# A change to a kernel

A Trainium2 kernel in raw Bass. Each change is traced through the code before it is run; then its result is given, and at the end why.

## The inputs

From the reference program:

~~~python
kernel_name = 'mk_sandwich_d2_jaxref_r8_e1aa6a'
~~~

The reference program's inputs, by name, type and shape:

~~~text
L0_attn_x: float32 [2, 1024, 512]
L0_attn_w_q: float32 [512, 512]
L0_attn_w_k: float32 [512, 512]
L0_attn_w_v: float32 [512, 512]
L0_attn_w_o: float32 [512, 512]
L0_ffn_gate_w: int32 [1376, 512]
L0_ffn_gate_s: float32 [1376, 1]
L0_ffn_up_w: int32 [1376, 512]
L0_ffn_up_s: float32 [1376, 1]
L0_ffn_down_w: int32 [512, 1376]
L0_ffn_down_s: float32 [512, 1]
L1_attn_Wqkv: float32 [512, 544]
L1_attn_Wo: float32 [512, 512]
L1_ffn_W: float32 [512, 512]
L1_ffn_b: float32 [512]
L1_ffn_A: float32 [8, 512, 16]
L1_ffn_B: float32 [8, 16, 512]
L1_ffn_p_scores: float32 [8]
~~~

## The kernel

This version passes the check below. Parts that the changes do not touch are left out, as marked.

~~~python
import itertools
from contextlib import ExitStack
import numpy as np
import concourse.bass as bass
from concourse import mybir
F32 = mybir.dt.float32
F32R = mybir.dt.float32r
BF16 = mybir.dt.bfloat16
I32 = mybir.dt.int32
ALU = mybir.AluOpType
ACT = mybir.ActivationFunctionType
AX = mybir.AxisListType
P = 128
BATCH, SEQ, D = 2, 1024, 512
TOK = BATCH * SEQ
NT = TOK // P
DC = D // P
BLK = 512
NB = TOK // BLK
TB = BLK // P
HEADS, HD = 32, 16
GH = 4
NG = HEADS // GH
ITS = BATCH * NG
HALF = 512
KT = SEQ // P
QT = HALF // P
SCALE = HD ** -0.5
FF = 1376
FT = -(-FF // P)
FLAST = FF - (FT - 1) * P
LN_EPS = 1e-5
ER = 128
# ... lines 34 to 38 left out
SHIFT = 2
SIDE = 64
SIDES = P // SIDE
GS = GH // SIDES
# ... lines 43 to 48 left out
    for kt in range(KT):
# ... lines 50 to 55 left out
def split_product(pe, out, left, right, start, stop):
    pe.matmul(out, left[0], right[0], start=start, stop=False)
    pe.matmul(out, left[0], right[1], start=False, stop=False)
    return pe.matmul(out, left[1], right[0], start=False, stop=stop)
class Norm:
    def __init__(self, sb, ps, sems, tag, buffers=2, blocks=2):
        self.x = sb(f"x{tag}", [P, blocks, TB, D], F32)
        self.xn = sb(f"xn{tag}", [P, TB, D], F32)
        self.high = sb(f"xhT{tag}", [P, buffers, DC, BLK], F32R)
        self.low = sb(f"xlT{tag}", [P, buffers, DC, BLK], F32R)
        self.buffers, self.blocks = buffers, blocks
        self.stats = sb(f"stats{tag}", [P, TB, 6], F32)
        self.mv = sb(f"mv{tag}", [P, TB, 2], F32)
        self.rstd = sb(f"rstd{tag}", [P, TB], F32)
        self.tp = ps(f"tp{tag}", [P, 2, DC, P], F32)
        self.loaded = sems("x_loaded")
        self.summed, self.meaned, self.padded, self.rooted, self.inverted, self.normed = (
            sems(n) for n in ("ln_stats", "ln_mean", "ln_var_eps", "ln_root", "ln_rstd", "ln_out"))
        self.turned, self.high_out, self.ready = sems("xn_turned"), sems("xhT_ready"), sems("xT_ready")
    def parts(self, nb, c, cols=slice(0, BLK)):
        b = nb % self.buffers
        return self.high[:, b, c, cols], self.low[:, b, c, cols]
def load_block(sp, n, x, nb, free=None):
# ... lines 79 to 108 left out
def norm_turn(pe, n, ident, nb, tiles=range(TB)):
# ... lines 110 to 117 left out
def norm_high(act, n, nb, tiles=range(TB)):
# ... lines 119 to 123 left out
def norm_low(dve, n, nb, tiles=range(TB)):
    for i in tiles:
        t = TB * nb + i
        dve.wait_ge(n.high_out, t + 1)
        cols = slice(i * P, (i + 1) * P)
        dve.tensor_tensor(n.low[:, nb % n.buffers, :, cols], n.tp[:, i % 2, :, :],
                          n.high[:, nb % n.buffers, :, cols].bitcast(F32), ALU.subtract).then_inc(n.ready, 1)
class Weights:
    def __init__(self, sb, sems, tag, aps):
        self.raw, self.high, self.low, self.order = {}, {}, {}, list(aps)
        self.aps = aps
        self.chunks = {k: ap.shape[0] // P for k, ap in aps.items()}
        self.loaded = {k: sems(f"{k}_loaded") for k in aps}
        self.high_out, self.ready = sems("weights_high"), sems("weights_ready")
        for k, ap in aps.items():
            shape = [P, ap.shape[0] // P, ap.shape[1]]
            self.raw[k] = sb(f"{k}_raw{tag}", shape, F32)
            self.high[k], self.low[k] = (sb(f"{k}_{x}{tag}", shape, F32R) for x in ("high", "low"))
    def load(self, sp):
        for k, ap in self.aps.items():
            sp.dma_start(self.raw[k][:, :, :], ap.rearrange("(c p) e -> p c e", p=P)).then_inc(self.loaded[k], 16)
    def split_high(self, act, keys):
        for k in keys:
            act.wait_ge(self.loaded[k], 16)
            for c in range(self.chunks[k]):
                act.activation(self.high[k][:, c, :], self.raw[k][:, c, :], ACT.Copy).then_inc(self.high_out, 1)
    def split_low(self, dve, keys):
        for k in keys:
            for c in range(self.chunks[k]):
# ... lines 153 to 190 stand in the diff
        sp.wait_ge(r.stored, 16 * nb)
    sp.dma_start(out[BLK * nb:BLK * (nb + 1), :].rearrange("(t p) d -> p t d", p=P), n.x[:, nb % n.blocks, :, :]
                 ).then_inc(r.stored, 16)
def store_last(sp, r, n, out):
    nb = NB - 1
    sp.wait_ge(r.stored, 16 * nb)
    for i in range(TB):
        sp.wait_ge(r.added, TB * nb + i + 1)
        sp.dma_start(out[BLK * nb + P * i:BLK * nb + P * (i + 1), :], n.x[:, nb % n.blocks, i, :]).then_inc(r.stored, 16)
    sp.wait_ge(r.stored, 16 * (nb + TB))
class BlockResidual:
    def __init__(self, sb, sems, tag, buffers=1):
        self.y = sb(f"y{tag}", [P, buffers, TB, D], F32)
        self.stats = sb(f"ystats{tag}", [P, TB, 6], F32)
        self.mv = sb(f"ymv{tag}", [P, TB, 2], F32)
        self.rstd = sb(f"yrstd{tag}", [P, TB], F32)
        self.buffers = buffers
        self.summed, self.meaned, self.padded, self.rooted, self.inverted, self.normed, self.added = (
            sems(n) for n in ("y_stats", "y_mean", "y_var_eps", "y_root", "y_rstd", "y_normed", "x_added"))
        self.stored = sems("x_stored")
    def tile(self, nb, i):
        return self.y[:, nb % self.buffers, i, :]
def block_residual_stats(dve, r, nb, y_ready):
    for i in range(TB):
        y_ready(i)
        dve.bn_stats(r.stats[:, i, :], r.tile(nb, i)).then_inc(r.summed, 1)
# ... lines 217 to 236 left out
def project(nc, sb, ps, sems, tag, x, ident, w_aps, outputs, constants=(), copies=()):
# ... lines 238 to 243 left out
    parts = sb(f"parts{tag}", [P, ns, 2, BLK], F32R)
    turned_v = outputs[vs[0]][4]
    vrows = slice(outputs[vs[0]][2], P)
# ... lines 247 to 252 left out
    made = sems("product_made")
    hi_out, low_out = sems("part0_ready"), sems("parts_ready")
    v_out, const_loaded, copied = sems("v_ready"), sems("constants_loaded"), sems("copies_made")
    stored = [sems(f"stored{i}") for i in range(3)]
# ... lines 257 to 264 left out
    with nc.Block() as block:
        @block.sync
        def _(sp):
            load_block(sp, n, x, 0)
            for dst, src in constants:
                sp.dma_start(dst, src).then_inc(const_loaded, 16)
            w.load(sp)
            load_block(sp, n, x, 1)
            def store(nb, first):
                for u, o in enumerate(outputs):
                    if u in splits:
                        s = splits.index(u)
                        sp.wait_ge(low_out, nb * ns + s + 1)
                        src = parts[o[3]:o[3] + o[4], s, :, :].bitcast(F32)
                    else:
                        s = vs.index(u)
                        sp.wait_ge(v_out, nb * nv + s + 1)
                        src = vout[:, :, :] if o[4] else vout[:, s, :].rearrange("p (g c) -> p g c", g=NG)
                    if not (first and u < 3):
                        sp.wait_ge(*(stores(u - 3, nb) if u >= 3 else stores(n_out + u - 3, nb - 1)))
                    sp.dma_start(o[-1](nb, s), src).then_inc(stored[u % 3], 16)
            for nb in range(NB):
                if nb + 2 < NB:
                    load_block(sp, n, x, nb + 2, (n.normed, TB * (nb + 1)))
                store(nb, nb == 0)
            for u in range(n_out - 3, n_out):
                sp.wait_ge(*stores(u, NB - 1))
# ... lines 292 to 314 left out
        def _(pool):
            for dst, src in copies:
                pool.dma_start(dst, src).then_inc(copied, 16)
            if copies:
                pool.wait_ge(copied, 16 * len(copies))
# ... lines 320 to 352 left out
        def _(pe):
            def products(nb, us, first):
                for u in us:
# ... lines 356 to 364 left out
                    if o[4] and u in vs:
                        pe.wait_ge(vt_out, nb + 1)
                        for t in range(TB):
                            ins = pe.transpose(bank[:, t * vwide:(t + 1) * vwide], vt[vrows, t * P:(t + 1) * P],
                                               ident[vrows, vrows])
                    elif u in splits:
                        for c in range(DC):
                            ins = split_product(pe, bank, w.parts(o[1], c, slice(o[2], o[2] + P)), n.parts(nb, c),
                                                c == 0, c == DC - 1)
                    else:
                        t = vs.index(u)
                        for c in range(DC):
                            ins = split_product(pe, bank, n.parts(nb, c, slice(t * P, (t + 1) * P)),
                                                w.parts(o[1], c, slice(o[2], o[2] + o[3])), c == 0, c == DC - 1)
                    ins.then_inc(made, 1)
            if constants:
                pe.wait_ge(const_loaded, 16 * len(constants))
            norm_turn(pe, n, ident, 0)
            for nb in range(NB):
                pe.wait_ge(n.ready, TB * (nb + 1))
                products(nb, range(0, 4), nb == 0)
# ... lines 386 to 398 stand in the diff
    vone = sb(f"v_ones{tag}", [P, 2, KT, vh, 2 * HD], F32)
    probs = sb(f"probs{tag}", [P, ring * GH, HALF], F32)
    maxes = sb(f"maxes{tag}", [P, 2, GH * QT], F32)
    junk = sb(f"junk{tag}", [P, JUNK, SEQ], BF16) if causal else None
    mrow = sb(f"mrow{tag}", [GH * QT, P], F32)
    mparts = sb(f"mparts{tag}", [GH * QT, SHIFT, P], F32R)
# ... lines 405 to 410 stand in the diff
    m_high, m_parts, m_rows = sems("max_high"), sems("max_parts_ready"), sems("max_rows_ready")
    pv_done, o_out = sems("probs_used"), sems("o_copied")
    def side(h):
        return SIDE * (h // GS)
    def key_width(half, qt):
        return (half * QT + qt + 1) * P if causal else SEQ
    TURNS = 2 * ITS
    UNITS = GH * QT
# ... lines 419 to 422 left out
    def plan_units():
# ... lines 424 to 427 left out
        at = [[] for _ in steps]
        before = []
# ... lines 430 to 433 left out
    before, units_at = plan_units()
    slot_of, slot_before = [], []
    holder, at = {}, 0
# ... lines 437 to 448 left out
        _, _, _, first, diagonal = steps[i]
# ... lines 450 to 483 left out
    for i in range(len(steps)):
        takes += [("exp", i, h) for h in heads_of(i)]
        takes += [("max", t, 0) for t in turn_after.get(i, ())]
    where = {take: n for n, take in enumerate(takes)}
# ... lines 488 to 493 stand in the diff
            for u in sides:
                for r, (a, b) in enumerate(zip(Q_PARTS, K_PARTS)):
                    dst = slice(SIDE * u + HD * r, SIDE * u + HD * r + HD)
                    engine.dma_start(qst[dst, buf, :, :, :].bitcast(F32), qparts(a, it, u)).then_inc(stacks, 16)
                    engine.dma_start(kst[dst, buf, :, :].bitcast(F32), kparts(b, it, u)).then_inc(stacks, 16)
                if causal:
                    engine.dma_start(qst[SIDE * u + MAIN:SIDE * u + top, buf, :, :, :].bitcast(F32),
                                     bias_q(it, u)).then_inc(stacks, 16)
        @block.sync
        def _(sp):
            def load_v(it):
                sp.dma_start(vload[:, :, :, :].rearrange("p k h d -> p k (h d)"), vrows(it)).then_inc(v_in, 16)
            def max_rows(t):
                it, half = divmod(t, 2)
                if t:
                    sp.wait_ge(m_rows, n_rows * t)
                for p, made in enumerate((m_high, m_parts)):
                    sp.wait_ge(made, t + 1)
                    for u in range(SIDES):
# ... lines 513 to 534 stand in the diff
                pool.wait_ge(v_in, 16 * (it + 1))
                if it >= 2:
                    pool.wait_ge(pv_done, first_of[2 * (it - 1)])
                pool.tensor_copy(vone[:, it % 2, :, :, 0:HD], vload[:, :, :, :]).then_inc(v_set, 1)
            def split_max(t):
                pool.wait_ge(m_high, t + 1)
# ... lines 541 to 546 stand in the diff
                    [rows - MAIN, 3 * kh, SEQ])).then_inc(fixed, 16)
            pool.memset(vone[:, :, :, :, :], 1.0).then_inc(v_set, 1)
            pool.wait_ge(v_set, 1)
# ... lines 550 to 560 stand in the diff
                n = where["max", t, 0]
                act.wait_ge(st_made, n + 1)
                if t:
                    act.wait_ge(m_rows, n_rows * t)
                turned = st_ps[0:UNITS, n % n_st, 0:P]
                act.activation(mparts[:, 0, :], turned, ACT.Copy, scale=-1.0).then_inc(m_high, 1)
                act.activation(mrow[:, :], turned, ACT.Copy, scale=-1.0).then_inc(st_used, 1)
            def exps(i):
                first = steps[i][3]
                order = heads_of(i)
                for h in order:
                    n = where["exp", i, h]
                    act.wait_ge(st_made, n + 1)
                    if h == order[0] and i >= ring:
                        act.wait_ge(pv_done, i - ring + 1)
                    act.activation(probs[:, (i % ring) * GH + h, first:HALF], st_ps[:, n % n_st, first:HALF],
# ... lines 577 to 583 stand in the diff
            for i, (it, half, kt, *_) in enumerate(steps):
                exps(i)
                if causal and kt == 0 and i:
                    copy_o(2 * it + half - 1)
                for t in turn_after.get(i, ()):
# ... lines 589 to 594 stand in the diff
                t, qt, h = units[n]
                width = key_width(t % 2, qt)
                if n % UNITS == 0 and t >= 2:
# ... lines 598 to 601 left out
                if causal:
                    if n >= JUNK and n % (JUNK // 2) == 0:
                        dve.wait_ge(maxed, n - JUNK // 2)
                    dve.tensor_tensor_reduce(junk[:, n % JUNK, 0:width], scores, ramp[:, SEQ - width:SEQ], 1.0, LOWEST, ALU.add,
                                             ALU.max, out).then_inc(maxed, 1)
                else:
# ... lines 608 to 623 stand in the diff
                t, qt, h = units[n]
                it, half = divmod(t, 2)
                a, b = row_parts(t, qt)[part]
# ... lines 627 to 630 left out
                at = slice(side(h), side(h) + top)
                ins = pe.matmul(s_ps[:, slot_of[n] + part, 0:b - a], qst[at, it % 3, half, h % GS, qt * P:(qt + 1) * P],
                                kst[at, it % 3, h % kh, a:b], start=True, stop=True)
                if part == len(row_parts(t, qt)) - 1:
                    ins.then_inc(scored, 1)
            def key_scores(i, h):
                it, half, kt, first, diagonal = steps[i]
                n = where["exp", i, h]
                if n >= n_st:
                    pe.wait_ge(st_used, n - n_st + 1)
                at = slice(side(h), side(h) + rows)
                ins = pe.matmul(st_ps[:, n % n_st, first:HALF], kst[at, it % 3, h % kh, kt * P:(kt + 1) * P],
                                qst[at, it % 3, half, h % GS, first:HALF], start=True, stop=not diagonal)
                if not diagonal:
                    ins.then_inc(st_made, 1)
            def mask_keys(i, h, a):
                n, first = where["exp", i, h], steps[i][3]
                at = slice(side(h), side(h) + SIDE)
# ... lines 649 to 660 left out
            def values(i):
# ... lines 662 to 665 left out
                if kt == 0 and t:
                    pe.wait_ge(o_out, t)
                pe.wait_ge(st_used, max(exps_of[i]) + 1)
                for h in range(GH):
                    ins = pe.matmul(o_ps[32 * h:32 * h + 32, first:HALF], vone[:, it % 2, kt, h % vh, :],
                                    probs[:, (i % ring) * GH + h, first:HALF], start=kt == 0, stop=i + 1 == first_of[t + 1])
                ins.then_inc(pv_done, 1)
# ... lines 673 to 678 left out
            for i, (it, half, kt, *_) in enumerate(steps):
                if kt == 0:
                    pe.wait_ge(m_rows, n_rows * (2 * it + half + 1))
# ... lines 682 to 687 left out
                        mask_keys(i, *which)
                if i:
                    values(i - 1)
# ... lines 691 to 815 stand in the diff
    wd = [sb(f"wd_{x_}{tag}", [P, FT, D], F32R) for x_ in ("high", "low")]
    sg = sb(f"sg{tag}", [P, FT], F32)
    su = sb(f"su{tag}", [P, FT], F32)
    ds = sb(f"ds{tag}", [P, D], F32)
    silu = sb(f"silu{tag}", [P, BLK], F32)
# ... lines 821 to 825 left out
    y_ps = ps(f"y_ps{tag}", [P, TB, D], F32)
    s_loaded, w_high, w_low = sems("scales_loaded"), sems("w_high"), sems("w_low")
    g_made, u_made, silu_out, h_out, hh_out, hl_out, y_made, y_scaled = (sems(k) for k in (
# ... lines 829 to 832 left out
    def gate_up_piece(j0, j1):
        cols = slice(j0 * P, min(j1 * P, FF))
# ... lines 835 to 856 left out
        rows, middle, cols = pieces[i][1].shape
        slot = i % 4
# ... lines 859 to 863 left out
        def _(sp):
            load_block(sp, n, x, 0)
            for i, piece in enumerate(pieces):
                if i >= 4:
                    sp.wait_ge(w_low, i - 3)
                sp.dma_start(landing(i), piece[0]).then_inc(landed[i % 4], 16)
                if i == 1:
                    for dst, src in ((sg, gate_s), (su, up_s), (ds, down_s)):
                        sp.dma_start(dst[:, :], src).then_inc(s_loaded, 16)
                if i == 3:
                    load_block(sp, n, x, 1)
            for nb in range(NB - 1):
                store_block(sp, r, n, x_out, nb)
                if nb + 2 < NB:
                    load_block(sp, n, x, nb + 2, (r.stored, 16 * (nb + 1)))
            store_last(sp, r, n, x_out)
        @block.gpsimd
        def _(pool):
            for nb in range(NB):
                block_residual_add(pool, r, n, nb)
        @block.scalar
        def _(act):
            def high(which):
                for i in which:
                    act.wait_ge(landed[i % 4], 16 * (i // 4 + 1))
                    act.activation(pieces[i][1], landing(i), ACT.Copy).then_inc(w_high, 1)
# ... lines 890 to 920 left out
            def low(which):
                for i in which:
                    dve.wait_ge(w_high, i + 1)
                    dve.tensor_tensor(pieces[i][2], landing(i), pieces[i][1].bitcast(F32),
                                      ALU.subtract).then_inc(w_low, 1)
# ... lines 926 to 1002 left out
def adapter_ffn(nc, sb, ps, sems, tag, x, out, ident, w_ap, b_ap, a_ap, bm_ap, p_ap):
# ... lines 1004 to 1021 left out
    with nc.Block() as block:
        @block.sync
        def _(sp):
            load_block(sp, n, x, 0)
            w.load(sp)
            sp.dma_start(bias[:, :], b_ap).then_inc(c_loaded, 16)
            sp.dma_start(scores[:, :], p_ap).then_inc(c_loaded, 16)
            load_block(sp, n, x, 1)
            load_block(sp, n, x, 2)
            load_block(sp, n, x, 3)
            for nb in range(NB - 1):
                store_block(sp, r, n, out, nb)
            store_last(sp, r, n, out)
        @block.gpsimd
        def _(pool):
            for nb in range(NB):
                block_residual_add(pool, r, n, nb)
# ... lines 1039 to 1133 left out
        def _(pe):
            norm_turn(pe, n, ident, 0)
            for nb in range(NB):
                pe.wait_ge(n.ready, TB * (nb + 1))
                if nb:
                    pe.wait_ge(u_scaled, nb)
                else:
                    pe.wait_ge(w.ready, w.count("a"))
                for c in range(DC):
                    ins = split_product(pe, u_ps[:, :], w.parts("a", c, slice(0, ER)), n.parts(nb, c),
                                        c == 0, c == DC - 1)
                ins.then_inc(u_made, 1)
                if nb == 0:
                    pe.wait_ge(w.ready, w.count("bm"))
                for i in range(TB):
                    t = TB * nb + i
                    cols = slice(i * P, (i + 1) * P)
                    if t >= 2:
                        pe.wait_ge(z_out, t - 1)
                    for c in range(DC):
                        ins = split_product(pe, z_ps[:, t % 2, :], n.parts(nb, c, cols),
                                            w.parts("w", c, slice(0, D)), c == 0, c == DC - 1)
                    ins.then_inc(z_made, 1)
                    pe.wait_ge(u_out, nb + 1)
                    if t >= 2:
                        pe.wait_ge(m_out, t - 1)
                    split_product(pe, m_ps[:, t % 2, :], (uh[:, nb % 2, cols], ul[:, nb % 2, cols]),
                                  w.parts("bm", 0, slice(0, D)), True, True).then_inc(m_made, 1)
# ... lines 1162 to 1174 stand in the diff
        bias_copy = nc.dram_tensor("bias_copy", (NG, SIDES, ALIBI, 2, GS * HALF), F32, kind="Internal").ap()
        v_rows = [nc.dram_tensor("v_rows0", (ITS, P, KT, GH * HD), F32, kind="Internal").ap(),
                  nc.dram_tensor("v_rows1", (BATCH, P, KT, HD), F32, kind="Internal").ap()]
        def one(i):
            return slice(i, i + 1) if isinstance(i, int) else bass.ds(i, 1)
# ... lines 1180 to 1195 left out
        def phase():
            ctx, mine = ExitStack(), []
            phases[0] += 1
            number = phases[0]
            def sb(name, shape, dt):
                return ctx.enter_context(nc.sbuf_tensor(name, shape, dt))
            def ps(name, shape, dt):
                return ctx.enter_context(nc.psum_tensor(name, shape, dt))
            def sems(name):
                mine.append(nc.alloc_semaphore(f"{name}_{number}"))
                return mine[-1]
            def give_back():
                nc.clear_and_free_semaphores(mine)
                nc.all_engine_barrier()
            ctx.callback(give_back)
            return ctx, sb, ps, sems
        out0 = [("split", "q", j * P, 0, P, SCALE, store_parts(q_parts[0], j)) for j in range(DC)]
        out0 += [("split", "k", j * P, 0, P, 1.0, store_parts(k_parts[0], j)) for j in range(DC)]
        out0 += [("v", "v", 0, D, False, store_v0) for _ in range(TB)]
        kv = HEADS * HD + 2 * HD - P
        out1 = [("split", "qkv", kv, P - 2 * HD, HD, 1.0, store_k1)]
# ... lines 1217 to 1223 stand in the diff
            with ctx:
                if layer == 0:
                    project(nc, sb, ps, sems, "A", xs[0], ident, {"q": w_q, "k": w_k, "v": w_v}, out0, consts, copied)
                else:
# ... lines 1228 to 1238 stand in the diff
                def heads_k(c, it, u):
                    if layer:
                        return k_parts[1][c, one(it // NG)].rearrange("b d (j t) -> (b d) j t", j=1)
                    v = k_parts[0].rearrange("c i (u j d) t -> c i u d j t", u=SIDES, d=HD)
                    return v[c, one(it), u].rearrange("i d j t -> (i d) j t")
                def v_of(it):
                    return v_rows[layer][one(it // NG if layer else it)].rearrange("i p k c -> (i p) k c")
                def bias_q(it, u):
# ... lines 1247 to 1259 stand in the diff
                    gated_ffn(nc, sb, ps, sems, "D", xs[1], xs[2], ident, gate_w, gate_s, up_w, up_s, down_w, down_s)
                else:
                    adapter_ffn(nc, sb, ps, sems, "I", xs[3], xs[4], ident, w1, b1, a1, bm1, p1)
def shape_constants():
# ... lines 1264 to 1266 left out
    def parts(a):
        high = rounded(a)
        return [high, rounded(a.astype(np.float32) - high)]
    later = np.arange(P)[None, :] > np.arange(P)[:, None]
    mask = np.where(later, np.float32(-1e30), np.float32(0))
    ramp = np.zeros((P, SEQ), np.float32)
    ramp[:, SEQ - P:] = mask
    row = np.arange(P) % SIDE
    halves = np.stack([np.eye(P)[SIDE * a + row] for a in range(2)], 1)
    masks = np.stack([mask.T[SIDE * a + row] for a in range(2)], 1)
    bf = np.dtype("bfloat16")
    pos = np.arange(SEQ, dtype=np.float32)
    slopes = (2.0 ** (-0.25 * np.arange(1, HEADS + 1, dtype=np.float64))).astype(np.float32)
    ones = np.ones((HEADS, SEQ), np.float32)
    q_rows = np.stack(parts(slopes[:, None] * ones) + parts(-slopes[:, None] * pos[None, :]))
    k_rows = np.stack([pos, pos] + [np.ones(SEQ, np.float32)] * (2 + SHIFT))
# ... lines 1283 to 1289 stand in the diff
    from concourse.bass_utils import run_bass_kernel_spmd as _run
    a = {k: np.asarray(v) for k, v in inputs.items()}
    def columns(v):
        return np.pad(v.reshape(FF), (0, FT * P - FF)).reshape(FT, P).T
# ... lines 1294 to 1315 left out
~~~

## The check

Each version is built for the chip and then run in the instruction-level simulator with its race detector on. The run must end, and the outputs must be finite and agree with the reference within bounds. A version can fail by a data race, a semaphore race, a deadlock, NaN or inf, wrong values, a read of memory that it has not written, or a refusal by the build. The simulator fills memory that was never written with NaN and refuses most reads of bytes that still belong to an earlier tile.

## Change 1, to the kernel above

~~~diff
--- before.py
+++ after.py
@@ -153,38 +153,18 @@
                 dve.wait_ge(self.high_out, self.count(k) - self.chunks[k] + c + 1)
                 dve.tensor_tensor(self.low[k][:, c, :], self.raw[k][:, c, :], self.high[k][:, c, :].bitcast(F32),
                                   ALU.subtract).then_inc(self.ready, 1)
+    def split_piece(self, pool, i):
+        k = self.order[0]
+        if i == 0:
+            pool.wait_ge(self.loaded[k], 16)
+        pool.tensor_copy(self.high[k][:, i, :], self.raw[k][:, i, :]).then_inc(self.high_out, 1)
+        pool.wait_ge(self.high_out, i + 1)
+        pool.tensor_tensor(self.low[k][:, i, :], self.raw[k][:, i, :], self.high[k][:, i, :].bitcast(F32),
+                           ALU.subtract).then_inc(self.ready, 1)
     def count(self, k):
         return sum(self.chunks[o] for o in self.order[:self.order.index(k) + 1])
     def parts(self, k, c, cols):
         return self.high[k][:, c, cols], self.low[k][:, c, cols]
-class Residual:
-    def __init__(self, sb, sems, tag):
-        self.stats = sb(f"ystats{tag}", [P, 6], F32)
-        self.mv = sb(f"ymv{tag}", [P, 2], F32)
-        self.rstd = sb(f"yrstd{tag}", [P, 1], F32)
-        self.yn = sb(f"yn{tag}", [P, 2, D], F32)
-        self.summed, self.meaned, self.padded, self.rooted, self.inverted, self.normed, self.added = (
-            sems(n) for n in ("y_stats", "y_mean", "y_var_eps", "y_root", "y_rstd", "y_normed", "x_added"))
-        self.stored = sems("x_stored")
-def residual_vector(dve, r, y, t):
-    dve.bn_stats(r.stats[:, :], y).then_inc(r.summed, 1)
-    dve.wait_ge(r.summed, t + 1)
-    dve.bn_aggr(r.mv[:, :], r.stats[:, :]).then_inc(r.meaned, 1)
-    dve.wait_ge(r.meaned, t + 1)
-    dve.tensor_scalar(r.mv[:, 1:2], r.mv[:, 1:2], LN_EPS, None, ALU.add).then_inc(r.padded, 1)
-    dve.wait_ge(r.rooted, t + 1)
-    dve.reciprocal(r.rstd[:, :], r.rstd[:, :]).then_inc(r.inverted, 1)
-    dve.wait_ge(r.inverted, t + 1)
-    if t >= 2:
-        dve.wait_ge(r.added, t - 1)
-    dve.tensor_scalar(r.yn[:, t % 2, :], y, r.mv[:, 0:1], r.rstd[:, :], ALU.subtract,
-                      ALU.mult).then_inc(r.normed, 1)
-def residual_root(act, r, t):
-    act.wait_ge(r.padded, t + 1)
-    act.activation(r.rstd[:, :], r.mv[:, 1:2], ACT.Sqrt).then_inc(r.rooted, 1)
-def residual_add(pool, r, x, t):
-    pool.wait_ge(r.normed, t + 1)
-    pool.tensor_tensor(x, x, r.yn[:, t % 2, :], ALU.add).then_inc(r.added, 1)
 def store_block(sp, r, n, out, nb):
     sp.wait_ge(r.added, TB * (nb + 1))
     if nb:
@@ -386,13 +366,13 @@
                 if nb < NB - 1:
                     norm_turn(pe, n, ident, nb + 1)
                 products(nb, range(4, n_out), nb == 0)
-def attention(nc, sb, ps, sems, tag, causal, qparts, kparts, vrows, ot, ident, ramp, halves, masks, fixed_k, bias_q):
+def attention(nc, sb, ps, sems, tag, causal, qparts, kparts, vrows, out, turns, inverses, ident, ramp, halves, masks, fixed_k, bias_q):
     bias_rows = ALIBI if causal else 0
     top = MAIN + bias_rows
     rows = top + SHIFT
     kh = 1 if causal else GS
     vh = 1 if causal else GH
-    ring, n_st = 4, 3
+    ring, n_st = 3, 3
     qst = sb(f"q_stack{tag}", [P, 3, 2, GS, HALF], F32R)
     kst = sb(f"k_stack{tag}", [P, 3, kh, SEQ], F32R)
     vload = sb(f"v_load{tag}", [P, KT, vh, HD], F32)
@@ -405,6 +385,13 @@
     s_ps = ps(f"s_ps{tag}", [P, 4, HALF], F32)
     st_ps = ps(f"st_ps{tag}", [P, n_st, HALF], F32)
     o_ps = ps(f"o_ps{tag}", [P, HALF], F32)
+    ob = sb(f"o_copy{tag}", [P, 3, HALF], F32)
+    packed = sb(f"o_packed{tag}", [P, 4, HALF], F32)
+    inverse = sb(f"o_inverse{tag}", [P, 4, HALF], F32)
+    few = sb(f"o_sums{tag}", [P, 2, GH * HALF // P], F32)
+    fewer = sb(f"o_recip{tag}", [P, 2, GH * HALF // P], F32)
+    o_stored, o_moved, s_moved, inverted = (sems(k) for k in ("o_stored", "o_moved", "sums_moved", "sums_inverted"))
+    i_stored, i_spread, divided = sems("inverses_stored"), sems("inverses_spread"), sems("o_divided")
     stacks, v_in, v_set, fixed = sems("stacks_loaded"), sems("v_loaded"), sems("v_spread"), sems("fixed_rows")
     scored, maxed = sems("row_scores_ready"), sems("row_max_ready")
     st_made, st_used = sems("key_scores_ready"), sems("key_scores_used")
@@ -488,6 +475,11 @@
     exps_of = [[where["exp", i, h] for h in range(GH)] for i in range(len(steps))]
     n_loads = 16 * SIDES * (2 * len(Q_PARTS) + (1 if causal else 0))
     n_rows = 16 * SHIFT * SIDES
+    def place(t):
+        it, half = divmod(t, 2)
+        at = slice(SIDE * (it % 2), SIDE * (it % 2) + SIDE)
+        cols = slice(SEQ * (it // NG) + HALF * half, SEQ * (it // NG) + HALF * half + HALF)
+        return at, it % NG // 2, cols, half + 2 * (it // 2 % 2)
     with nc.Block() as block:
         def load_stacks(engine, it, sides=range(SIDES)):
             buf = it % 3
@@ -513,22 +505,63 @@
                         row = SIDE * u + top + p
                         sp.dma_start(qst[row:row + 1, it % 3, half, :, :].rearrange("r h (q c) -> r (h q) c", c=P).bitcast(F32),
                                      mparts[GS * QT * u:GS * QT * (u + 1), p, :].bitcast(F32)).then_inc(m_rows, 16)
+            def store_turn(t):
+                sp.wait_ge(o_out, t + 1)
+                sp.dma_start(turns[t].rearrange("h s c q -> (h s c) q"), ob[:, t % 3, :]).then_inc(o_stored, 16)
+            def fetch(t):
+                at, _, _, slot = place(t)
+                sp.wait_ge(o_stored, 16 * (t + 1))
+                if t >= 8:
+                    sp.wait_ge(divided, t - 7)
+                sp.dma_start(packed[at, slot, :], turns[t].rearrange("h s c q -> s h c q")[0]).then_inc(o_moved, 16)
+                if t >= 2:
+                    sp.wait_ge(inverted, t - 1)
+                sp.dma_start(few[:, t % 2, :], turns[t].rearrange("h s c q -> s c h q")[1, 0].rearrange(
+                    "h (p c) -> h p c", c=GH * HALF // P)).then_inc(s_moved, 16)
+            def store_inverse(t):
+                sp.wait_ge(inverted, t + 1)
+                sp.dma_start(inverses[t].rearrange("h (p c) -> (h p) c", c=GH * HALF // P), fewer[:, t % 2, :]
+                             ).then_inc(i_stored, 16)
+            def spread_inverse(t):
+                at, _, _, slot = place(t)
+                sp.wait_ge(i_stored, 16 * (t + 1))
+                sp.dma_start(inverse[at, slot, :], inverses[t].rearrange("h (c q) -> h c q", c=1).broadcast_to(
+                    [GH, HD, HALF])).then_inc(i_spread, 16)
+            def after_rows(t):
+                if 0 <= t - 3 < TURNS:
+                    store_turn(t - 3)
+                if 0 <= t - 4 < TURNS:
+                    fetch(t - 4)
+                if 0 <= t - 6 < TURNS:
+                    store_inverse(t - 6)
+                if 0 <= t - 7 < TURNS:
+                    spread_inverse(t - 7)
             load_stacks(sp, 0, range(0, 1))
             load_v(0)
             sp.wait_ge(stacks, n_loads)
             load_stacks(sp, 1)
+            out.w.load(sp)
+            out.load(sp, 0)
+            sp.wait_ge(out.x_loaded, 16)
+            out.load(sp, 1)
             for it in range(ITS):
                 max_rows(2 * it)
                 if it < ITS - 1:
                     sp.wait_ge(v_set, it + 2)
                     load_v(it + 1)
+                after_rows(2 * it)
                 max_rows(2 * it + 1)
+                after_rows(2 * it + 1)
                 if it:
                     sp.wait_ge(st_made, max(exps_of[first_of[2 * it] - 1]) + 1)
                 if it < ITS - 2:
                     sp.wait_ge(stacks, n_loads * (it + 2))
                     load_stacks(sp, it + 2)
+            for t in range(TURNS, TURNS + 7):
+                after_rows(t)
             sp.wait_ge(m_rows, n_rows * TURNS)
+            sp.wait_ge(i_spread, 16 * TURNS)
+            out.sync(sp)
         @block.gpsimd
         def _(pool):
             def spread(it):
@@ -541,6 +574,17 @@
                 pool.wait_ge(st_used, where["max", t, 0] + 1)
                 pool.tensor_tensor(mparts[:, 1, :], mrow[:, :], mparts[:, 0, :].bitcast(F32),
                                    ALU.subtract).then_inc(m_parts, 1)
+            def divide(t):
+                at, chunk, cols, slot = place(t)
+                pool.wait_ge(o_moved, 16 * (t + 1))
+                pool.wait_ge(i_spread, 16 * (t + 1))
+                pool.tensor_tensor(out.on[at, chunk, cols], packed[at, slot, :], inverse[at, slot, :],
+                                   ALU.mult).then_inc(divided, 1)
+            def after_split(t):
+                if t >= 8:
+                    divide(t - 8)
+                if 3 <= t < 3 + out.w.count("wo"):
+                    out.w.split_piece(pool, t - 3)
             for u in range(SIDES):
                 pool.dma_start(kst[SIDE * u + MAIN:SIDE * u + rows, :, :, :].rearrange("r b h t -> r (b h) t"), fixed_k[
                     ALIBI - bias_rows:, :].rearrange("r (b t) -> r b t", b=1).broadcast_to(
@@ -550,11 +594,16 @@
             spread(0)
             for t in early_turns:
                 split_max(t)
+                after_split(t)
             for i, (it, half, kt, *_) in enumerate(steps):
                 for t in turn_after.get(i, ()):
                     split_max(t)
+                    after_split(t)
                 if i - first_of[2 * it] == 1 and it < ITS - 1:
                     spread(it + 1)
+            for t in range(TURNS - 8, TURNS):
+                divide(t)
+            out.gpsimd(pool)
         @block.scalar
         def _(act):
             def take_max(t):
@@ -577,7 +626,9 @@
                                    ACT.Exp).then_inc(st_used, 1)
             def copy_o(t):
                 act.wait_ge(pv_done, first_of[t + 1])
-                act.activation(ot(*divmod(t, 2)), o_ps[:, :], ACT.Copy).then_inc(o_out, 1)
+                if t >= 3:
+                    act.wait_ge(o_stored, 16 * (t - 2))
+                act.activation(ob[:, t % 3, :], o_ps[:, :], ACT.Copy).then_inc(o_out, 1)
             load_stacks(act, 0, range(1, SIDES))
             for t in early_turns:
                 take_max(t)
@@ -589,6 +640,7 @@
                     take_max(t)
             if causal:
                 copy_o(TURNS - 1)
+            out.scalar(act, divided, TURNS // BATCH)
         @block.vector
         def _(dve):
             def maximum(n):
@@ -608,16 +660,28 @@
                     dve.reduce_max(out, scores, AX.X).then_inc(maxed, 1)
             def copy_o(t):
                 dve.wait_ge(pv_done, first_of[t + 1])
-                dve.tensor_copy(ot(*divmod(t, 2)), o_ps[:, :]).then_inc(o_out, 1)
+                if t >= 3:
+                    dve.wait_ge(o_stored, 16 * (t - 2))
+                dve.tensor_copy(ob[:, t % 3, :], o_ps[:, :]).then_inc(o_out, 1)
+            def invert(t):
+                dve.wait_ge(s_moved, 16 * (t + 1))
+                if t >= 2:
+                    dve.wait_ge(i_stored, 16 * (t - 1))
+                dve.reciprocal(fewer[:, t % 2, :], few[:, t % 2, :]).then_inc(inverted, 1)
             for n in before:
                 maximum(n)
             for i, (it, half, kt, *_) in enumerate(steps):
                 for n in units_at[i]:
                     maximum(n)
+                if kt == 1 and 2 * it + half >= 5:
+                    invert(2 * it + half - 5)
                 if not causal and kt == 0 and i:
                     copy_o(2 * it + half - 1)
             if not causal:
                 copy_o(TURNS - 1)
+            for t in range(TURNS - 5, TURNS):
+                invert(t)
+            out.vector(dve, s_ps)
         @block.tensor
         def _(pe):
             def row_scores(n, part):
@@ -691,125 +755,106 @@
                 for t in turn_after.get(i, ()):
                     turn_max(t)
             values(len(steps) - 1)
-def output(nc, sb, ps, sems, tag, x, x_out, ident, ot, wo_ap):
-    w = Weights(sb, sems, tag, {"wo": wo_ap})
-    xt = sb(f"xt{tag}", [P, 2, TB, D], F32)
-    recip = sb(f"recip{tag}", [P, HEADS], F32)
-    on = sb(f"on{tag}", [P, D], F32)
-    onh = sb(f"onhT{tag}", [P, 2, DC, P], F32R)
-    onl = sb(f"onlT{tag}", [P, 2, DC, P], F32R)
-    r = Residual(sb, sems, tag)
-    a_ps = ps(f"a_ps{tag}", [P, 2, NG, P], F32)
-    b_ps = ps(f"b_ps{tag}", [P, 2, DC, P], F32)
-    y_ps = ps(f"y_ps{tag}", [P, 2, D], F32)
-    x_loaded, turned, inverted, scaled = sems("x_loaded"), sems("o_turned"), sems("sums_inverted"), sems("o_scaled")
-    back, high_out, ready, made = sems("o_turned_back"), sems("ohT_ready"), sems("oT_ready"), sems("y_made")
-    with nc.Block() as block:
-        @block.sync
-        def _(sp):
-            w.load(sp)
-            for nb in range(NB + 1):
-                if nb < NB:
-                    if nb:
-                        sp.wait_ge(x_loaded, 16 * nb)
-                    if nb >= 2:
-                        sp.wait_ge(r.stored, 16 * (nb - 1))
-                    sp.dma_start(xt[:, nb % 2, :, :], x[BLK * nb:BLK * (nb + 1), :].rearrange(
-                        "(t p) d -> p t d", p=P)).then_inc(x_loaded, 16)
-                if nb:
-                    sp.wait_ge(r.added, TB * nb)
-                    if nb > 1:
-                        sp.wait_ge(r.stored, 16 * (nb - 1))
-                    sp.dma_start(x_out[BLK * (nb - 1):BLK * nb, :].rearrange("(t p) d -> p t d", p=P),
-                                 xt[:, (nb - 1) % 2, :, :]).then_inc(r.stored, 16)
-            sp.wait_ge(r.stored, 16 * NB)
-        @block.tensor
-        def _(pe):
-            def turn(t):
-                if t >= 2:
-                    pe.wait_ge(scaled, t - 1)
-                for g in range(NG):
-                    ins = pe.transpose(a_ps[:, t % 2, g, :], ot(t // (SEQ // P), g, t % (SEQ // P)), ident[:, :])
-                ins.then_inc(turned, 1)
-            def turn_back(t):
-                pe.wait_ge(scaled, t + 1)
-                if t >= 2:
-                    pe.wait_ge(ready, t - 1)
-                for c in range(DC):
-                    ins = pe.transpose(b_ps[:, t % 2, c, :], on[:, c * P:(c + 1) * P], ident[:, :])
-                ins.then_inc(back, 1)
-            turn(0)
-            turn(1)
-            turn_back(0)
-            for t in range(NT):
-                if t < NT - 2:
-                    turn(t + 2)
-                if t < NT - 1:
-                    turn_back(t + 1)
-                if t == 0:
-                    pe.wait_ge(w.ready, w.count("wo"))
-                pe.wait_ge(ready, t + 1)
-                if t >= 2:
-                    pe.wait_ge(r.normed, t - 1)
-                for c in range(DC):
-                    ins = split_product(pe, y_ps[:, t % 2, :], (onh[:, t % 2, c, :], onl[:, t % 2, c, :]),
-                                        w.parts("wo", c, slice(0, D)), c == 0, c == DC - 1)
-                ins.then_inc(made, 1)
-        @block.vector
-        def _(dve):
-            def scale(t):
-                dve.wait_ge(turned, t + 1)
-                if t:
-                    dve.wait_ge(scaled, t)
-                sums = a_ps[:, t % 2, :, :].rearrange("p g (h c) -> p (g h) c", h=GH)
-                dve.reciprocal(recip[:, :], sums[:, :, HD]).then_inc(inverted, 1)
-                dve.wait_ge(inverted, t + 1)
-                if t:
-                    dve.wait_ge(back, t)
-                dve.tensor_tensor(on[:, :].rearrange("p (h c) -> p h c", c=HD), sums[:, :, 0:HD],
-                                  recip[:, :].rearrange("p (h a) -> p h a", a=1).broadcast_to([P, HEADS, HD]),
-                                  ALU.mult).then_inc(scaled, 1)
-            def low(t):
-                dve.wait_ge(high_out, t + 1)
-                if t >= 2:
-                    dve.wait_ge(made, t - 1)
-                dve.tensor_tensor(onl[:, t % 2, :, :], b_ps[:, t % 2, :, :], onh[:, t % 2, :, :].bitcast(F32),
-                                  ALU.subtract).then_inc(ready, 1)
-            scale(0)
-            w.split_low(dve, w.order)
-            low(0)
-            scale(1)
-            for t in range(NT):
-                if t < NT - 2:
-                    scale(t + 2)
-                if t < NT - 1:
-                    low(t + 1)
-                if t:
-                    dve.wait_ge(made, t)
-                    residual_vector(dve, r, y_ps[:, (t - 1) % 2, :], t - 1)
-            dve.wait_ge(made, NT)
-            residual_vector(dve, r, y_ps[:, (NT - 1) % 2, :], NT - 1)
-        @block.scalar
-        def _(act):
-            def high(t):
-                act.wait_ge(back, t + 1)
-                if t >= 2:
-                    act.wait_ge(made, t - 1)
-                act.activation(onh[:, t % 2, :, :], b_ps[:, t % 2, :, :], ACT.Copy).then_inc(high_out, 1)
-            w.split_high(act, w.order)
-            high(0)
-            for t in range(NT):
-                if t < NT - 1:
-                    high(t + 1)
-                if t:
-                    residual_root(act, r, t - 1)
-            residual_root(act, r, NT - 1)
-        @block.gpsimd
-        def _(pool):
-            for t in range(NT):
-                if t % TB == 0:
-                    pool.wait_ge(x_loaded, 16 * (t // TB + 1))
-                residual_add(pool, r, xt[:, t // TB % 2, t % TB, :], t)
+            out.tensor(pe, s_ps)
+class Output:
+    def __init__(self, sb, sems, tag, x, x_out, wo_ap, power):
+        self.x, self.x_out, self.power = x, x_out, power
+        self.on = sb(f"on{tag}", [P, DC, TOK], F32)
+        self.w = Weights(sb, sems, tag, {"wo": wo_ap})
+        self.xt = sb(f"xt{tag}", [P, 2, TB, D], F32)
+        self.onh = sb(f"onhT{tag}", [P, 3, DC, P], F32R)
+        self.onl = sb(f"onlT{tag}", [P, 3, DC, P], F32R)
+        self.stats = sb(f"ystats{tag}", [P, 2, 6], F32)
+        self.mv = sb(f"ymv{tag}", [P, 2, 2], F32)
+        self.rstd = sb(f"yrstd{tag}", [P, 2], F32)
+        self.yn = sb(f"yn{tag}", [P, 2, D], F32)
+        self.x_loaded, self.high_out, self.ready, self.made = (sems(n) for n in (
+            "x_loaded", "ohT_ready", "oT_ready", "y_made"))
+        self.summed, self.meaned, self.padded, self.rooted, self.normed, self.added, self.stored = (sems(n) for n in (
+            "y_stats", "y_mean", "y_var_eps", "y_rstd", "y_normed", "x_added", "x_stored"))
+    def load(self, sp, nb):
+        sp.dma_start(self.xt[:, nb % 2, :, :], self.x[BLK * nb:BLK * (nb + 1), :].rearrange("(t p) d -> p t d", p=P)
+                     ).then_inc(self.x_loaded, 16)
+    def sync(self, sp):
+        for nb in range(NB):
+            if nb >= 1:
+                sp.wait_ge(self.added, TB * nb)
+                if nb >= 2:
+                    sp.wait_ge(self.stored, 16 * (nb - 1))
+                self.store(sp, nb - 1)
+            if 1 <= nb < NB - 1:
+                sp.wait_ge(self.stored, 16 * nb)
+                sp.wait_ge(self.x_loaded, 16 * (nb + 1))
+                self.load(sp, nb + 1)
+        sp.wait_ge(self.added, TB * NB)
+        sp.wait_ge(self.stored, 16 * (NB - 1))
+        self.store(sp, NB - 1)
+        sp.wait_ge(self.stored, 16 * NB)
+    def store(self, sp, nb):
+        sp.dma_start(self.x_out[BLK * nb:BLK * (nb + 1), :].rearrange("(t p) d -> p t d", p=P), self.xt[:, nb % 2, :, :]
+                     ).then_inc(self.stored, 16)
+    def tensor(self, pe, y_ps):
+        pe.wait_ge(self.w.ready, self.w.count("wo"))
+        for t in range(NT):
+            pe.wait_ge(self.ready, t + 1)
+            if t >= 4:
+                pe.wait_ge(self.normed, t - 3)
+            for c in range(DC):
+                ins = split_product(pe, y_ps[:, t % 4, :], (self.onh[:, t % 3, c, :], self.onl[:, t % 3, c, :]),
+                                    self.w.parts("wo", c, slice(0, D)), c == 0, c == DC - 1)
+            ins.then_inc(self.made, 1)
+    def scalar(self, act, divided, turns):
+        for t in range(NT):
+            if t % (NT // BATCH) == 0:
+                act.wait_ge(divided, turns * (t // (NT // BATCH) + 1))
+            if t >= 3:
+                act.wait_ge(self.made, t - 2)
+            act.activation(self.onh[:, t % 3, :, :], self.on[:, :, t * P:(t + 1) * P], ACT.Copy).then_inc(self.high_out, 1)
+    def vector(self, dve, y_ps):
+        def low(t):
+            dve.wait_ge(self.high_out, t + 1)
+            if t >= 3:
+                dve.wait_ge(self.made, t - 2)
+            dve.tensor_tensor(self.onl[:, t % 3, :, :], self.on[:, :, t * P:(t + 1) * P],
+                              self.onh[:, t % 3, :, :].bitcast(F32), ALU.subtract).then_inc(self.ready, 1)
+        def measure(t):
+            dve.wait_ge(self.made, t + 1)
+            dve.bn_stats(self.stats[:, t % 2, :], y_ps[:, t % 4, :]).then_inc(self.summed, 1)
+            dve.wait_ge(self.summed, t + 1)
+            if t >= 2:
+                dve.wait_ge(self.normed, t - 1)
+            dve.bn_aggr(self.mv[:, t % 2, :], self.stats[:, t % 2, :]).then_inc(self.meaned, 1)
+            dve.wait_ge(self.meaned, t + 1)
+            dve.tensor_scalar(self.mv[:, t % 2, 1:2], self.mv[:, t % 2, 1:2], LN_EPS, None, ALU.add).then_inc(self.padded, 1)
+        def apply(t):
+            dve.wait_ge(self.rooted, t + 1)
+            if t >= 2:
+                dve.wait_ge(self.added, t - 1)
+            dve.tensor_scalar(self.yn[:, t % 2, :], y_ps[:, t % 4, :], self.mv[:, t % 2, 0:1],
+                              self.rstd[:, t % 2:t % 2 + 1], ALU.subtract, ALU.mult).then_inc(self.normed, 1)
+        low(0)
+        low(1)
+        for t in range(NT):
+            measure(t)
+            if t < NT - 2:
+                low(t + 2)
+            apply(t)
+    def gpsimd(self, pool):
+        def root(t):
+            pool.wait_ge(self.padded, t + 1)
+            if t >= 2:
+                pool.wait_ge(self.normed, t - 1)
+            pool.tensor_tensor(self.rstd[:, t % 2:t % 2 + 1], self.mv[:, t % 2, 1:2], self.power[:, :], ALU.pow
+                               ).then_inc(self.rooted, 1)
+        def add(t):
+            pool.wait_ge(self.normed, t + 1)
+            if t % TB == 0:
+                pool.wait_ge(self.x_loaded, 16 * (t // TB + 1))
+            x = self.xt[:, t // TB % 2, t % TB, :]
+            pool.tensor_tensor(x, x, self.yn[:, t % 2, :], ALU.add).then_inc(self.added, 1)
+        for t in range(NT):
+            root(t)
+            add(t)
 def gated_ffn(nc, sb, ps, sems, tag, x, x_out, ident, gate_w, gate_s, up_w, up_s, down_w, down_s):
     n, r = Norm(sb, ps, sems, tag, buffers=1), BlockResidual(sb, sems, tag)
     wg, wu = ([sb(f"w{k}_{x_}{tag}", [P, DC, FF], F32R) for x_ in ("high", "low")] for k in "gu")
@@ -1162,13 +1207,16 @@
                     if i in (1, 2) and nb < NB - 1:
                         norm_turn(pe, n, ident, nb + 1, range(2 * i - 2, 2 * i))
 def build(nc, x, w_q, w_k, w_v, w_o, gate_w, gate_s, up_w, up_s, down_w, down_s, wqkv, wo1, w1, b1, a1, bm1,
-          p1, ident_in, ramp_in, halves_in, masks_in, fixed_k, bias_q_in, out):
+          p1, ident_in, ramp_in, halves_in, masks_in, power_in, fixed_k, bias_q_in, out):
     with ExitStack() as whole:
         xs = [x] + [nc.dram_tensor(f"x{k}", (TOK, D), F32, kind="Internal").ap() for k in range(1, 4)] + [out]
         ident = whole.enter_context(nc.sbuf_tensor("ident", [P, P], F32))
         ramp = whole.enter_context(nc.sbuf_tensor("ramp", [P, SEQ], F32))
         halves = whole.enter_context(nc.sbuf_tensor("halves", [P, 2, P], BF16))
         masks = whole.enter_context(nc.sbuf_tensor("masks", [P, 2, P], BF16))
+        power = whole.enter_context(nc.sbuf_tensor("power", [P, 1], F32))
+        turns = [nc.dram_tensor(f"turns{l}", (2 * ITS, GH, 2, HD, HALF), F32, kind="Internal").ap() for l in range(2)]
+        inverses = [nc.dram_tensor(f"inverses{l}", (2 * ITS, GH, HALF), F32, kind="Internal").ap() for l in range(2)]
         q_parts = [nc.dram_tensor(f"q_parts{l}", (2, ITS, GH * HD, SEQ), F32, kind="Internal").ap() for l in range(2)]
         k_parts = [nc.dram_tensor("k_parts0", (2, ITS, GH * HD, SEQ), F32, kind="Internal").ap(),
                    nc.dram_tensor("k_parts1", (2, BATCH, HD, SEQ), F32, kind="Internal").ap()]
@@ -1217,7 +1265,7 @@
         out1 += [("split", "qkv", j * P, 0, P, SCALE, store_parts(q_parts[1], j)) for j in range(DC)]
         out1 += [("v", "qkv", P - 2 * HD, 2 * HD, True, store_v1)]
         consts = [(ident[:, :], ident_in), (ramp[:, :], ramp_in), (halves[:, :, :], halves_in),
-                  (masks[:, :, :], masks_in)]
+                  (masks[:, :, :], masks_in), (power[:, :], power_in)]
         copied = [(bias_copy.rearrange("g u r f t -> (g u r f) t"), bias_q_in)]
         for layer in range(2):
             ctx, sb, ps, sems = phase()
@@ -1228,11 +1276,6 @@
                     project(nc, sb, ps, sems, "F", xs[2], ident, {"qkv": wqkv}, out1)
             with ExitStack() as kept:
                 tag = "BG"[layer]
-                oT = kept.enter_context(nc.sbuf_tensor(f"oT{tag}", [P, ITS, 2, HALF], F32))
-                def ot(it, half):
-                    if isinstance(it, int):
-                        return oT[:, it, half, :]
-                    return oT[:, bass.ds(it, 1), half, :].rearrange("p a t -> p (a t)")
                 def heads_q(c, it, u):
                     v = q_parts[layer].rearrange("c i (u j d) (f t) -> c i u d f j t", u=SIDES, d=HD, f=2)
                     return v[c, it, u]
@@ -1247,13 +1290,9 @@
                     return bias_copy[it % NG, u].rearrange("r f (j t) -> r f j t", j=GS)
                 ctx, sb, ps, sems = phase()
                 with ctx:
-                    attention(nc, sb, ps, sems, tag, layer == 1, heads_q, heads_k, v_of, ot, ident, ramp,
-                              halves, masks, fixed_k, bias_q)
-                ctx, sb, ps, sems = phase()
-                def o_tile(b, g, q):
-                    return oT[:, b * NG + g, q // QT, (q % QT) * P:(q % QT + 1) * P]
-                with ctx:
-                    output(nc, sb, ps, sems, "CH"[layer], xs[2 * layer], xs[2 * layer + 1], ident, o_tile, (w_o, wo1)[layer])
+                    out_stage = Output(sb, sems, "CH"[layer], xs[2 * layer], xs[2 * layer + 1], (w_o, wo1)[layer], power)
+                    attention(nc, sb, ps, sems, tag, layer == 1, heads_q, heads_k, v_of, out_stage, turns[layer],
+                              inverses[layer], ident, ramp, halves, masks, fixed_k, bias_q)
             ctx, sb, ps, sems = phase()
             with ctx:
                 if layer == 0:
@@ -1283,7 +1322,7 @@
     bias_q = q_rows.reshape(ALIBI, NG, SIDES, GS, 2, HALF).transpose(1, 2, 0, 4, 3, 5)
     return {
         "ident": np.eye(P, dtype=np.float32), "ramp": ramp, "halves": halves.astype(bf),
-        "masks": masks.astype(bf), "fixed_k": k_rows, "bias_q": np.ascontiguousarray(bias_q).reshape(-1, GS * HALF),
+        "masks": masks.astype(bf), "power": np.full((P, 1), -0.5, np.float32), "fixed_k": k_rows, "bias_q": np.ascontiguousarray(bias_q).reshape(-1, GS * HALF),
     }
 def kernel(**inputs):
     import concourse.bacc as _bacc
~~~

### Trace

1. Hunks in order.
- `Weights.split_piece`: added for the gpsimd queue, touching `high_out` and `ready`. `Residual` and its three helpers are removed.
- `attention` signature: takes `out, turns, inverses`. `ring` goes 4 → 3, so `probs` shrinks.
- New SBUF `ob` (3 slots), `packed` and `inverse` (4 slots), `few` and `fewer` (2 slots). Seven new semaphores.
- `place(t)`: maps a turn to partitions, chunk, columns and slot.
- Sync queue: `store_turn`, `fetch`, `store_inverse`, `spread_inverse` in `after_rows`; early loads for the output stage; tail loop; `out.sync`.
- gpsimd: `divide`, `after_split`, `out.gpsimd`.
- Scalar and vector: `copy_o` into `ob`, `invert`, `out.scalar`, `out.vector`.
- Tensor: `out.tensor` on `s_ps`. `output` becomes class `Output`.
- `build`: `power`, `turns`, `inverses`; `oT` is removed; `consts` grows by one.

2. Space, layer 0, bytes per partition.
- Attention: `qst` 24576, `kst` 24576, `vload` 2048, `vone` 8192, `probs` 3*4*2048 = 24576, `maxes` 128, `mrow` 512, `mparts` 1024: 85632.
- Persistent: 512+4096+512+512+4 = 5636.
- Output: `on` 32768, `wo` three times 8192 = 24576, `xt` 16384, `onh` and `onl` 12288, `yn` 4096, small 72: 90184.
- New: 6144+8192+8192+256 = 22784.
- Total 204236 against about 208 KiB. It fits by more than 8 KiB. Layer 1 drops 19.5 KiB of `kst`, `vload` and `vone` and adds `junk`, whose `JUNK` is on a line left out.
- PSUM: 4+3+1 = 8 banks. `Output` takes none.

3. `place`. Turn 0: partitions 0..63, chunk 0, columns 0..511, slot 0. Turn 2 (it 1): partitions 64..127, slot 0. Turn 4: slot 2. Turn 8 (it 4): partitions 0..63, slot 0 again. The period is 8 turns, and `fetch(t)` waits `divided` >= t-7, which covers turn t-8. `spread_inverse(t)` follows `fetch(t)` on the same queue, so the same wait covers `inverse`. The last turn, 31, gives it 15, chunk 3, columns 1536..2047. `out.on` is fully written.

4. Can the lagged stages deadlock? `after_rows(t)` waits for `copy_o(t-3)`, which runs as turn t-2 starts, and for `invert(t-6)`, placed at kt 1 of turn t-1. Neither needs `max_rows(t+1)`, if row maxima run about one turn ahead; `plan_units` is partly left out. `divide(t-8)` needs `spread_inverse(t-8)`, in `after_rows(t-1)`. The tail reaches `spread_inverse(31)` at t = 38, `range(TURNS, TURNS + 7)` ends at 38, and `invert(27..31)` and `divide(24..31)` complete the counts. No cycle is visible.

5. Buffer reuse. `ob[t % 3]` is rewritten after `o_stored` >= 16*(t-2), which means stores 0..t-3 if the count is unambiguous. `few` waits `inverted` t-1; `fewer` waits `i_stored` 16*(t-1). The numbers suit the slots, provided that each DMA count identifies particular DMAs. That proviso needs its own step.

6. Which stores can be in flight on `o_stored`? In `after_rows(t')` the order is `store_turn(t'-3)`, then `fetch(t'-4)` with `sp.wait_ge(o_stored, 16 * (t + 1))`.
- t'=3: `store_turn(0)` is issued. No `fetch` follows, since t-4 is negative.
- t'=4: `store_turn(1)` waits only `o_out` >= 2 and is issued. Then `fetch(0)` waits `o_stored` >= 16.
- Does anything make store 0 finish before store 1 is issued? Between them stand a wait on `st_made`, a stack load (`stacks`), `max_rows(4)` (`m_rows`, `m_high`, `m_parts`), a wait on `v_set` with `load_v(3)`, and `o_out` >= 2. `copy_o(1)` has no `o_stored` wait because t < 3. None is fed by store 0's completion.
- So both may be in flight, and 16 may come from store 1, or from a mix of both. `fetch(0)` may then read `turns[0]` before it has landed.

7. Is same-queue order enough? The Trainium skill's DMA page says completion is not FIFO per issuing engine, and that when two DMAs in flight share one semaphore, a wait for 16·(k+1) can pass before DMA k has landed. So the queue does not close it. A middle trip, t'=12: stores 0..7 are known done from `fetch(7)` in `after_rows(11)`, store 8 was issued there, and store 9 is issued now. `copy_o(9)` waits `o_stored` >= 112, only up to store 6. `fetch(8)` waits 144 with stores 8 and 9 both open. The overlap recurs every turn.

8. The other new DMA counts.
- `i_stored`: `store_inverse(t)` is issued before `spread_inverse(t-1)` waits 16*t, with store t-1 possibly open. Same shape.
- `s_moved`: `fetch(1)` is issued with only `inverted` rules from t >= 2, so fetches 0 and 1 can overlap while `invert(0)` waits 16.
- `o_moved`: `divide(t)` waits 16*(t+1), and `fetch(t+1)` need not follow completion of `fetch(t)`.
- `i_spread`: likewise, no wait separates consecutive spreads.
- By contrast, `out.load(sp, 1)` follows `sp.wait_ge(out.x_loaded, 16)`, `out.sync` waits `stored` before each next store, and `max_rows` waits `m_rows` at n_rows*t first. Those streams are serialised; the new ones are not.

9. Output stage. PE writes `y_ps[:, t % 4]` over `s_ps` after `ready` >= t+1, which the vector queue posts after its maxima. Reuse at t=4 waits `normed` >= 1. `onh` slot t%3 waits `made` t-2. `mv`, `rstd` and `yn` slots wait `normed` t-1 or `added` t-1. `load(2)` waits `stored` 16 and `x_loaded` 32. `split_piece` waits its own `high_out` before reading `high`. Each closes.

10. Operands. gpsimd touches SBUF only. `ALU.pow` with `power` -0.5 on var+eps gives rstd; the Trainium skill does not say whether gpsimd takes pow. The sums row is s=1, c=0, element HD of each head's 32 rows. DMA sides of unequal rank, [64,512] against [4,16,512], hold equal counts; `max_rows` already pairs [1,8,128] with [8,128]. `power` is loaded by `consts`, and PE waits `16 * len(constants)`.

11. Weighing: space, slots, tail counts and output arithmetic hold. The first fault expected is the wait on `o_stored` for turn 0 with `store_turn(1)` already outstanding: different increments can meet it. It recurs on five semaphores. A dependent data race on `turns[0]` is the second reading. The forecast is a semaphore race; the remaining doubt is whether the simulator treats DMAs on one queue as completing in order.

Verdict before the run: it fails with a semaphore race (chance of passing: 29 in 100).

### Result

The version failed with a semaphore race.

~~~text
SemaphoreRace: SP (I-1466) waits for semaphore $114 o_stored_2 >= 16, which can be met by SP (I-1439) (incremented it to 16) and also by SP (I-1464) (incremented it to 32): on hardware the wait may pass after either.
~~~

## Trying a fix

Steps 6 and 8 found this: in layer 0, `fetch(0)` waits for `o_stored_2` >= 16 while `store_turn(0)` and `store_turn(1)`, the two SP writers named, are both open. Each new DMA stream needs its predecessor's full count before its next issue.

~~~diff
--- before.py
+++ after.py
@@ -507,7 +507,12 @@
                                      mparts[GS * QT * u:GS * QT * (u + 1), p, :].bitcast(F32)).then_inc(m_rows, 16)
             def store_turn(t):
+                if t:
+                    sp.wait_ge(o_stored, 16 * t)
                 sp.wait_ge(o_out, t + 1)
                 sp.dma_start(turns[t].rearrange("h s c q -> (h s c) q"), ob[:, t % 3, :]).then_inc(o_stored, 16)
             def fetch(t):
+                if t:
+                    sp.wait_ge(o_moved, 16 * t)
+                    sp.wait_ge(s_moved, 16 * t)
                 at, _, _, slot = place(t)
                 sp.wait_ge(o_stored, 16 * (t + 1))
@@ -520,8 +525,12 @@
                     "h (p c) -> h p c", c=GH * HALF // P)).then_inc(s_moved, 16)
             def store_inverse(t):
+                if t:
+                    sp.wait_ge(i_stored, 16 * t)
                 sp.wait_ge(inverted, t + 1)
                 sp.dma_start(inverses[t].rearrange("h (p c) -> (h p) c", c=GH * HALF // P), fewer[:, t % 2, :]
                              ).then_inc(i_stored, 16)
             def spread_inverse(t):
+                if t:
+                    sp.wait_ge(i_spread, 16 * t)
                 at, _, _, slot = place(t)
                 sp.wait_ge(i_stored, 16 * (t + 1))
~~~

Increment t of each of the five counts now comes after increments 0 to t-1, so a wait for 16·(t+1) has one meaning on every queue. The added waits concern only DMAs that SP has already issued, so they close no cycle, and space is unchanged. The remaining risk is a second fault that the first one hid, such as the `pow` result or an ordering in the fused output stage. Chance of passing: 82 in 100.

The patched version failed with a data race.

~~~text
RaceCondition: Serialization hazard (Pool instruction with Q7 core 0 reading SBUF partitions 64-79 then Pool instruction with Q7 core 4 reading SBUF partitions 64-79): the earlier instruction is Pool instruction #37 and engine Pool is only synchronized with Pool instructions through #36 when the current instruction issues; two Q7 cores both reading, or both writing, the same 16 SBUF partitions at the same time can corrupt data and hang the Pool engine (seen on trn2 hardware). Make the Pool engine wait for the earlier instruction's completion before it issues the current one.
Earlier instruction:
I-2437 :  PL TensorTensor wait:S[inverses_spread_2]>=48 out=[dt.float32@onC_set+524288:[[8192, 64], [1, 512]]] in=[dt.float32@o_packedB_set+131072:[[2048, 64], [1, 512]], dt.float32@o_inverseB_set+131072:[[2048, 64], [1, 512]]] op=AluOpType.mult  update:S[o_divided_2]++1
Current instruction:
[cut]
~~~

### A second try, on top of the first

The run stopped on a different fault; the `o_stored_2` error no longer shows. The earlier instruction, waiting for 48 = 16·3, is `divide(2)`: `place(2)` gives partitions 64 to 127. Q7 cores count from the operand's start, so core 0 takes 64 to 79. In a Pool instruction starting at 0 that spans all partitions, core 4 takes them. The current instruction is cut; it is likely the copy in `spread`, since `split_piece` ends at turn 6 and `divide(2)` runs at turn 10. Change 1 brought the offset operand in, without a wait on its completion. Pool must wait after `divide`, and after the wide copies and splits that can precede it. Waiting on each instruction's own semaphore covers both orders; the final divides before `out.gpsimd(pool)` are covered too.

~~~diff
--- before.py
+++ after.py
@@ -162,4 +162,5 @@
         pool.tensor_tensor(self.low[k][:, i, :], self.raw[k][:, i, :], self.high[k][:, i, :].bitcast(F32),
                            ALU.subtract).then_inc(self.ready, 1)
+        pool.wait_ge(self.ready, i + 1)
     def count(self, k):
         return sum(self.chunks[o] for o in self.order[:self.order.index(k) + 1])
@@ -579,4 +580,5 @@
                     pool.wait_ge(pv_done, first_of[2 * (it - 1)])
                 pool.tensor_copy(vone[:, it % 2, :, :, 0:HD], vload[:, :, :, :]).then_inc(v_set, 1)
+                pool.wait_ge(v_set, it + 2)
             def split_max(t):
                 pool.wait_ge(m_high, t + 1)
@@ -590,4 +592,5 @@
                 pool.tensor_tensor(out.on[at, chunk, cols], packed[at, slot, :], inverse[at, slot, :],
                                    ALU.mult).then_inc(divided, 1)
+                pool.wait_ge(divided, t + 1)
             def after_split(t):
                 if t >= 8:
~~~

Pool alone raises these counts: `divided` is t+1 after `divide(t)`, `v_set` is it+2 after `spread(it)` with the memset counted, and `ready` is i+1 after piece i. Each wait follows its own producer, so it adds no deadlock. The wide instructions starting at 0 and the divides starting at 64 then no longer overlap. A fault in the output stage, which the run may not have reached, remains the main risk. Chance of passing: 82 in 100.

The patched version passed the check.

The patched version passed, so the run bears out the two repairs together; it was not run on a chip, and no wait was tested alone. The patch cures both faults and keeps all of the change. It gives up overlap within each new DMA stream and between some Pool instructions. The wait after a `divide` on partitions 0 to 63 is more than the core mapping needs. So is the one in `split_piece`: its last piece comes at turn 6, and the wait after `divide(0)`, at turn 8, already stands between it and `divide(2)`. The first try's sentence that each stream needs its predecessor's full count before its next issue is stricter than the rule: a DMA may also be issued after the wait that must not count it. That `spread` was the second instruction rests partly on left-out step planning.

## Why change 1 failed

The deciding rule for the first fault is in the message, and the Trainium skill's DMA page agrees: of two DMAs in flight on one semaphore, a count short of both does not tell which landed. Before the change these streams did not exist, because `copy_o` wrote straight into `oT` in SBUF.

The second fault has its own rule, from the message: two Q7 cores may not both read, or both write, the same 16 partitions at once. The skill's GPSIMD page adds that consecutive Pool instructions are no barrier between the cores. Before the change, the printed operands of Pool's compute instructions in the attention stage began at partition 0, so each partition kept its core.

By the DMA rule above a chip could also be harmed by the first fault: `fetch(0)` could read `turns[0]` before it is written (not run).

The trace in hindsight. The forecast was right. Step 6 decided the first fault, and step 7 supplied the rule.

One claim in step 7 is false: "stores 0..7 are known done from `fetch(7)`". `after_rows(11)` issues `store_turn(8)` before `fetch(7)` waits for 128, so increments of store 8 can help fill that count.

Step 4 rested partly on the left-out body of `plan_units`. The result settles the doubt in step 11 about whether DMAs on one queue count as ordered: for this pair they do not. The four other streams of step 8 were not reported; the patched version adds a wait for each.

The trace missed the second fault. Step 3 gave turn 2 partitions 64..127, but no step, not even step 10 on the operands, asked which Q7 core serves them.

To carry over. When a change adds a stream of DMAs that share one semaphore, check for each wait that every DMA whose increment it does not count is ordered after that wait, or after the increments that it counts; issuing the DMAs on the same queue does not give that order. A wait for the previous DMA's full count before each issue is one way to make it. When it adds a Pool instruction that starts at another partition, check which core serves each partition in the instructions around it.
